# A change to a kernel

A Trainium2 kernel in raw Bass. Each change is traced through the code before it is run; then its result is given, and at the end why.

## The inputs

The reference program's inputs, by name, type and shape:

~~~text
L0_attn_x: float32 [2, 1024, 512]
L0_attn_Wq: float32 [512, 512]
L0_attn_bq: float32 [512]
L0_attn_Wk: float32 [512, 512]
L0_attn_bk: float32 [512]
L0_attn_Wv: float32 [512, 512]
L0_attn_bv: float32 [512]
L0_attn_Wo: float32 [512, 512]
L0_attn_bo: float32 [512]
L0_ffn_gate_w: float32 [1792, 512]
L0_ffn_gate_su: float32 [1792, 4]
L0_ffn_gate_sv: float32 [4, 512]
L0_ffn_up_w: float32 [1792, 512]
L0_ffn_up_su: float32 [1792, 4]
L0_ffn_up_sv: float32 [4, 512]
L0_ffn_down_w: float32 [512, 1792]
L0_ffn_down_su: float32 [512, 4]
L0_ffn_down_sv: float32 [4, 1792]
L1_attn_in_proj_w: float32 [10304, 512]
L1_attn_conv_weight: float32 [6144, 4]
L1_attn_conv_bias: float32 [6144]
L1_attn_dt_bias: float32 [64]
L1_attn_A_log: float32 [64]
L1_attn_D: float32 [64]
L1_attn_norm_weight: float32 [4096]
L1_attn_out_proj_w: float32 [512, 4096]
L1_ffn_w_gate_up: float32 [2752, 512]
L1_ffn_w_down: float32 [512, 1376]
~~~

## The kernel

This version passes the check below. Parts that the changes do not touch are left out, as marked.

~~~python
from contextlib import ExitStack
import concourse.bass as bass
from concourse import mybir
ALU = mybir.AluOpType
ACT = mybir.ActivationFunctionType
AX = mybir.AxisListType
F32 = mybir.dt.float32
F32R = mybir.dt.float32r
BF16 = mybir.dt.bfloat16
B, L, D = 2, 1024, 512
P = 128
TT = L // P
KT = D // P
HALF = 512
EPS = 1e-5
NEG = -1e30
AH, HD = 32, 16
QUAD = 4
NQ = AH // QUAD
VW = HD + 1
# ... lines 21 to 26 left out
GI = HPG * MP
XT = GI // P
CT = XT + 2
UNITS = 2 * MG
CPH = HALF // P
PROJ_AT = [(0, 1), (2,), (3, 4), (5,)]
SPLIT_AT = {1: (0, 1), 2: (2,), 3: (3, 4), 4: (5,)}
W_PER_G = CT + KT + XT
PROJ_PER_B = 2 * CT * MG
START = 1
ATT, PROJ, FFN0, STEPS_DT, MAMBA, FFN1, PHASES = range(7)
POST, PRE = range(2)
def build(nc, x, w_attn, qk_bias, bv, bo, w_ffn0, lr0, lr0_const, w_ffn1,
          w_mamba, w_dt, conv_par, dt_bias, a_log, d_skip, out):
    ctx = ExitStack()
    with ctx:
        def sb(name, shape, dt=F32, stack=ctx):
            return stack.enter_context(nc.sbuf_tensor(name, shape, dt))
        def sem(name):
            return ctx.enter_context(nc.semaphore(name))
        banks = ctx.enter_context(nc.psum_tensor("banks", [P, 8, HALF], F32))
        bank = [banks[:, i, :] for i in range(8)]
        X = sb("X", [P, TT, D])
        Y = sb("Y", [P, TT, D])
# ... lines 51 to 57 left out
        after = sb("after", [P, P])
# ... lines 59 to 68 left out
        with ExitStack() as s:
            xn = sb("xn", [P, 2, D], stack=s)
        with ExitStack() as s:
            V = sb("V", [P, TT, AH, VW], stack=s)
            with ExitStack() as s2:
# ... lines 74 to 77 left out
                wqk_raw = sb("wqk_raw", [P, 2, D], stack=s2)
                wqk_hi = sb("wqk_hi", [P, 2, D], F32R, stack=s2)
                wqk_lo = sb("wqk_lo", [P, 2, D], F32R, stack=s2)
# ... lines 81 to 86 left out
                rsum = sb("rsum", [P, CPH, QUAD], stack=s2)
                with ExitStack() as s3:
                    wv_raw = sb("wv_raw", [P, KT, D], stack=s3)
                    wv_hi = sb("wv_hi", [P, KT, D], F32R, stack=s3)
                    wv_lo = sb("wv_lo", [P, KT, D], F32R, stack=s3)
                    bv_sb = sb("bv_sb", [P, D], stack=s3)
                with ExitStack() as s3:
# ... lines 94 to 100 stand in the diff
            bo_sb = sb("bo_sb", [P, D], stack=s)
        with ExitStack() as s:
            sb("under_xn_2", [P, 2, D], stack=s)
            f_raw = [sb(f"f_raw{i}", [P, 3, D], stack=s) for i in range(2)]
            f_hi = [sb(f"f_hi{i}", [P, 3, D], F32R, stack=s) for i in range(2)]
            f_lo = [sb(f"f_lo{i}", [P, 3, D], F32R, stack=s) for i in range(2)]
            f_lr = [sb(f"f_lr{i}", [RANK, 3 * P], stack=s) for i in range(2)]
            f_lrc = sb("f_lrc", [RANK, 3 * D], stack=s)
# ... lines 109 to 112 left out
        with ExitStack() as s:
# ... lines 114 to 116 left out
            with ExitStack() as s2:
                m_raw = sb("m_raw", [P, 2, D], stack=s2)
                wx_hi = sb("wx_hi", [P, CT, D], F32R, stack=s2)
                wx_lo = sb("wx_lo", [P, CT, D], F32R, stack=s2)
                wg_hi = sb("wg_hi", [P, KT, D], F32R, stack=s2)
                wg_lo = sb("wg_lo", [P, KT, D], F32R, stack=s2)
                wy_hi = sb("wy_hi", [P, XT, D], F32R, stack=s2)
                wy_lo = sb("wy_lo", [P, XT, D], F32R, stack=s2)
                cpar = sb("cpar", [P, CT * (MK + 1) + XT], stack=s2)
# ... lines 126 to 154 left out
                g_th = sb("g_th", [P, GI], stack=s2)
                yv = sb("yv", [P, GI], stack=s2)
                ss = sb("ss", [P, 1], stack=s2)
                rg = sb("rg", [P, 1], stack=s2)
                yn = sb("yn", [P, GI], stack=s2)
                yt_hi = sb("yt_hi", [P, XT, P], F32R, stack=s2)
                yt_lo = sb("yt_lo", [P, XT, P], F32R, stack=s2)
# ... lines 162 to 170 stand in the diff
        wv_in, wv_ready, v_used = sem("wv_in"), sem("wv_ready"), sem("v_used")
        wo_in, wo_ready, at_done, at_hi, at_free, o_done, o_free = (
            sem(n) for n in ("wo_in", "wo_ready", "at_done", "at_hi", "at_free", "o_done", "o_free"))
        wqk_in, wqk_ready, wqk_used = sem("wqk_in"), sem("wqk_ready"), sem("wqk_used")
        ring_done, ring_free = sem("ring_done"), sem("ring_free")
        part_hi_ready, part_lo_ready = sem("part_hi_ready"), sem("part_lo_ready")
        stacked = [sem("stacked0"), sem("stacked1")]
        ones_rows = sem("ones_rows")
        mx_ready, misc_done, misc_free = sem("mx_ready"), sem("misc_done"), sem("misc_free")
        mt_ready, mt_in = sem("mt_ready"), sem("mt_in")
        st_done = [sem("st_done0"), sem("st_done1")]
        exp_done = [sem("exp_done0"), sem("exp_done1")]
        masked = [sem("masked0"), sem("masked1")]
        pv_done, ot_ready, o_zero = sem("pv_done"), sem("ot_ready"), sem("o_zero")
        F = [{n: sem(f"{n}_{i}") for n in (
# ... lines 186 to 188 left out
        dt_w_in, dt_w_ready, dt_mm, dt_sum, dt_soft, dt_a, dt_cs, dt_exp = (
            sem(n) for n in ("dt_w_in", "dt_w_ready", "dt_mm", "dt_sum", "dt_soft", "dt_a", "dt_cs", "dt_exp"))
        m_raw_in = [sem("m_raw_in0"), sem("m_raw_in1")]
        m_hi, m_split, cpar_in = sem("m_hi"), sem("m_split"), sem("cpar_in")
        gt_ready, m_zero = sem("gt_ready"), sem("m_zero")
        proj_done, gate_done = sem("proj_done"), sem("gate_done")
        pre_ready, conv_ready, cth_ready, xbc_ready = (
            sem(n) for n in ("pre_ready", "conv_ready", "cth_ready", "xbc_ready"))
        gate_th, gate_used = sem("gate_th"), sem("gate_used")
        xtr_done, x_tm_ready = sem("xtr_done"), sem("x_tm_ready")
        bc_done, bc_ready = sem("bc_done"), sem("bc_ready")
        au_ready, d_done, decay_ready, m_ready = (sem(n) for n in ("au_ready", "d_done", "decay_ready", "m_ready"))
        pool_x = sem("pool_x")
        inter_done, inter_used, intra_done, y_ready = (
            sem(n) for n in ("inter_done", "inter_used", "intra_done", "y_ready"))
        ss_ready, rg_ready, yn_ready = sem("ss_ready"), sem("rg_ready"), sem("yn_ready")
# ... lines 205 to 211 stand in the diff
        def held(eng, semaphore, value):
            eng.wait_ge(semaphore, value)
            eng.sem_inc(held_waits, 1)
        def leave(eng, b, phase):
            eng.drain().then_inc(phase_end, 1)
        def enter(eng, b, phase):
            held(eng, phase_end, START + b * (5 * PHASES) + 5 * phase)
        STEPS = [(s, j) for s in range(2) for j in range(CPH * (s + 1))]
        PIECES = [(h, i, s, min((i + 1) * P - s * HALF, HALF), s == i // CPH)
                  for h in range(QUAD) for i in range(TT) for s in range(i // CPH + 1)]
        NS, NP = len(STEPS), len(PIECES)
        RING = 4 * (NQ // 2) + TT + NQ * NP
        STACKED = 16 * 6 * QUAD
        AHEAD = 8
# ... lines 226 to 236 stand in the diff
            for _ in range(AHEAD):
                yield "piece", *pieces.pop(0)
            for t in range(NQ):
                for n in range(NS):
                    if n == NS - AHEAD // 4 and t + 1 < NQ:
                        yield "maxima", t + 1
                    for q in range(4):
                        if q < 2:
                            yield "scores", t, n, q
                        elif n > 0:
                            yield "values", t, n - 1, q - 2
                        if pieces:
                            yield "piece", *pieces.pop(0)
                    if n == 1 and t > 0:
                        yield "turn", t - 1, 1
                    if n == 7:
                        yield "turn", t, 0
                    if t % 2 and n < 8 and n % 2 and (t + 3) // 2 < NQ // 2:
                        yield "proj", (t + 3) // 2, n // 2
                for q in range(2):
                    yield "values", t, NS - 1, q
            yield "turn", NQ - 1, 1
        ORDER = list(attention_order())
        def m_uses(last):
            uses = []
            for c in range(TT):
                s = c // CPH
                if not (last and s == 1):
                    uses += [("proj", s * CT + ft) for ft in PROJ_AT[c % CPH]]
                uses.append(("gate", c))
            return uses
        @block.sync
# ... lines 269 to 275 stand in the diff
                        held(sp, wqk_ready, b * 8 + 2 * f)
                        held(sp, part_lo_ready, b * 16 + 4 * f)
                    sp.dma_start(wqk_raw[:], w_attn[KT + 2 * f:KT + 2 * f + 2].rearrange("n p c -> p n c")
                                 ).then_inc(wqk_in, 16)
                    sp.dma_start(qk_b[:], qk_bias[f]).then_inc(wqk_in, 16)
                def stack(t):
                    f, par = t // 2, t % 2
                    held(sp, part_hi_ready, b * 16 + 4 * f + 4)
                    held(sp, part_lo_ready, b * 16 + 4 * f + 4)
                    if t >= 4:
                        held(sp, pv_done, b * (NQ * NS) + (t - 3) * NS)
                    for h in range(QUAD):
                        src = slice(HD * (QUAD * par + h), HD * (QUAD * par + h + 1))
                        for dst, which, parts in ((stack_q[f % 2], 0, (part_hi, part_hi, part_lo)),
                                                  (stack_k[f % 2], 1, (part_hi, part_lo, part_hi))):
                            for r, part in enumerate(parts):
                                at = 64 * par + HD * r
                                sp.dma_start(dst[at:at + HD, h, :].bitcast(F32),
                                             part[src, which, :].bitcast(F32)).then_inc(stacked[par], 16)
                def put_maxima(t):
                    held(sp, mt_ready, b * NQ + t + 1)
                    for r, part in ((0, mt_hi), (1, mt_lo)):
                        at = 64 * (t % 2) + ROWS + r
                        sp.dma_start(stack_q[t // 2 % 2][at:at + 1, :, :].bitcast(F32),
                                     part[:].bitcast(F32)).then_inc(mt_in, 16)
# ... lines 301 to 305 left out
                sp.dma_start(wv_raw[:], w_attn[0:KT].rearrange("n p c -> p n c")).then_inc(wv_in, 16)
# ... lines 307 to 311 left out
                held(sp, v_used, b + 1)
# ... lines 313 to 318 left out
                put_maxima(2)
                load_qk(3)
                stack(4)
                stack(5)
                put_maxima(3)
                put_maxima(4)
                stack(6)
# ... lines 326 to 335 stand in the diff
                    f = F[i]
                    def load(p, par, first):
                        t = p * 2 + par
                        if not first:
                            held(sp, f["w_ready"], (b * n + t) * 3 - 3)
                        sp.dma_start(f_raw[par][:], w[t].rearrange("m p c -> p m c")).then_inc(f[f"raw_in{par}"], 16)
                        if lowrank:
# ... lines 343 to 352 left out
                leave(sp, b, FFN0)
                enter(sp, b, STEPS_DT)
                for dst, src in ((wdt_raw[:], w_dt), (dtb[:], dt_bias), (alog[:], a_log), (dsk[:], d_skip)):
                    sp.dma_start(dst, src).then_inc(dt_w_in, 16)
                leave(sp, b, STEPS_DT)
                def m_load(g, at, use, first=False):
                    if not first:
                        held(sp, m_split, b * (MG * W_PER_G) + use - 1)
# ... lines 361 to 364 left out
                def m_group(g, last):
                    for n in range(CT, W_PER_G):
                        m_load(g, n, g * W_PER_G + n)
                    if not last:
                        for n in range(CT - 1):
                            m_load(g + 1, n, g * W_PER_G + (W_PER_G + n))
                        held(sp, conv_ready, b * PROJ_PER_B + g * (2 * CT) + 2 * CT)
                        held(sp, m_split, b * (MG * W_PER_G) + g * W_PER_G + W_PER_G)
                        sp.dma_start(cpar[:], conv_par[g + 1]).then_inc(cpar_in, 16)
                        m_load(g + 1, CT - 1, g * W_PER_G + (W_PER_G + CT - 1))
                with sp.Fori(0, MG - 1) as g:
                    m_group(g, False)
                m_group(MG - 1, True)
                leave(sp, b, MAMBA)
# ... lines 379 to 387 stand in the diff
            def three(dst, a_hi, a_lo, w_hi, w_lo, kt, first, last):
                pe.matmul(dst, a_hi(kt), w_hi(kt), start=first, stop=False)
                pe.matmul(dst, a_lo(kt), w_hi(kt), start=False, stop=False)
                return pe.matmul(dst, a_hi(kt), w_lo(kt), start=False, stop=last)
            def tokens(dst, i, w_hi, w_lo, cols=None):
                tok = slice(i * P, (i + 1) * P)
                for kt in range(KT):
# ... lines 395 to 397 left out
            def features(dst, w_hi, w_lo, s):
                tok = slice(s * HALF, (s + 1) * HALF)
# ... lines 400 to 413 left out
            def ffn(b, i, n, lowrank):
                f = F[i]
                def factor(p, par, m, first=False):
# ... lines 417 to 420 left out
                    if not (first and m < 2):
                        pe.wait_ge(f["weff"], (b * n + t) * 3 + m - 1)
                    if m < 2:
                        for k in range(KT):
                            r = pe.matmul(dst[:, k * P:(k + 1) * P],
                                          f_lrc[:, m * D + k * P:m * D + (k + 1) * P],
                                          f_lr[par][:, m * P:(m + 1) * P], start=True, stop=True,
                                          skip_group_check=True)
                    else:
                        r = pe.matmul(dst[:], f_lr[par][:, 2 * P:3 * P], f_lrc[:, 2 * D:3 * D],
                                      start=True, stop=True)
                    r.then_inc(f["lr_done"], 1)
                def gate(t, par, s, first=False):
                    if s == 0:
                        pe.wait_ge(f["w_ready"], (b * n + t) * 3 + 1)
                    if not first:
# ... lines 437 to 442 left out
                def down(t, par, i, first=False):
                    if i == 0:
                        pe.wait_ge(f["w_ready"], (b * n + t) * 3 + 3)
                    if i % CPH == 0:
                        pe.wait_ge(f["h_ready"], (b * n + t) * 2 + (i // CPH + 1))
                    for i in (i, i + 1):
                        if not (first and i < 2):
                            pe.wait_ge(f["dn_used"], (b * n + t) * TT + i - 1)
                        tok = slice(i * P, (i + 1) * P)
# ... lines 452 to 454 left out
                def step(p, par, more2, more1, first=False):
                    t = p * 2 + par
                    for q in range(4):
# ... lines 458 to 461 left out
                        down(t, par, 2 * q, first)
# ... lines 463 to 477 left out
            with pe.Fori(0, B) as b:
# ... lines 479 to 483 left out
                for what, *arg in ORDER:
# ... lines 485 to 501 left out
                    elif what == "piece":
# ... lines 503 to 505 left out
                        if n == 0:
                            pe.wait_ge(stacked[t % 2], (b * (NQ // 2) + t // 2 + 1) * STACKED)
# ... lines 508 to 517 left out
                    elif what == "maxima":
                        t, = arg
                        pe.wait_ge(mx_ready, b * NQ + t + 1)
                        pe.wait_ge(misc_free, START + b * (3 * NQ) + misc)
                        pe.transpose(bank[7][0:QUAD * TT, 0:P], mx[:, 0, :], ident[:]).then_inc(misc_done, 1)
                        misc += 1
                    elif what == "scores":
# ... lines 525 to 531 left out
                        if n == 0 and p == 0:
                            pe.wait_ge(mt_in, START + (b * NQ + t + 1) * 32)
                        pe.wait_ge(exp_done[p], START + it)
# ... lines 535 to 541 left out
                    elif what == "values":
# ... lines 543 to 546 left out
                        if j == 0 and p == 0:
                            pe.wait_ge(ot_ready, START + b * (2 * NQ) + 2 * t + s)
                        if j * P >= s * HALF:
                            pe.wait_ge(masked[p], b * (NQ * TT) + (t * TT + j + 1))
                        else:
                            pe.wait_ge(exp_done[p], START + it + 1)
# ... lines 553 to 557 left out
                        if p == 1:
                            r.then_inc(pv_done, 1)
                    elif what == "turn":
                        t, s = arg
                        pe.wait_ge(ot_ready, START + b * (2 * NQ) + 2 * t + s + 1)
                        pe.wait_ge(misc_free, START + b * (3 * NQ) + misc)
# ... lines 564 to 569 left out
                for i in range(TT + 1):
# ... lines 571 to 577 left out
                    if i > 0:
                        if i == 1:
                            pe.wait_ge(wo_ready, b + 1)
# ... lines 581 to 583 left out
                        tokens(bank[(i - 1) % 2][:], i - 1, wo_hi, wo_lo).then_inc(o_done, 1)
# ... lines 585 to 602 left out
                def bank_read(g, at, uses):
                    if at < 2:
                        pe.wait_ge(pre_ready, b * PROJ_PER_B + CT + g * (2 * CT))
                        pe.wait_ge(gate_used, START + (b * MG + g) * TT)
                        return
                    kind, n = uses[at - 2]
                    if kind == "proj":
                        pe.wait_ge(pre_ready, b * PROJ_PER_B + CT + g * (2 * CT) + (n + 1))
                    else:
                        pe.wait_ge(gate_used, START + (b * MG + g) * TT + (n + 1))
                def turn_out(it):
                    pe.wait_ge(yn_ready, START + it + 1)
# ... lines 615 to 617 left out
                def project_out(it):
                    pe.wait_ge(yt_ready, START + it + 1)
# ... lines 620 to 632 left out
                def m_group(g, first, last):
                    uses = m_uses(last)
                    at = 0
                    for c in range(TT):
# ... lines 637 to 641 left out
                        pe.wait_ge(yt_ready, START + (it if start else it - 1))
                        pe.wait_ge(x_tm_ready, START + it)
# ... lines 644 to 654 left out
                        while uses[at][0] == "proj":
# ... lines 656 to 664 left out
                            if not turned:
                                pe.wait_ge(x_tm_ready, START + it + 1)
# ... lines 667 to 670 left out
                        if not turned:
                            pe.wait_ge(x_tm_ready, START + it + 1)
# ... lines 673 to 676 left out
                        tokens(bank[at % 2][:], c, wg_hi, wg_lo).then_inc(gate_done, 1)
# ... lines 678 to 719 left out
        def _(act):
# ... lines 721 to 723 left out
            def normed_y(e):
                for i in range(TT):
                    if i % CPH == 0:
                        act.wait_ge(rstd_ready[POST], e * 2 + i // CPH + 1)
                    act.activation(Y[:, i, :], Y[:, i, :], ACT.Identity, scale=rstd[:, POST, i:i + 1],
                                   bias=shift[:, POST, i:i + 1]).then_inc(y_normed, 1)
            def normed_x(e):
                for i in range(TT + 1):
                    if i < TT:
                        if i % CPH == 0:
                            act.wait_ge(rstd_ready[PRE], e * 2 + i // CPH + 1)
                        if i >= 2:
                            act.wait_ge(xt_done, e * TT + i - 1)
                        act.activation(xn[:, i % 2, :], X[:, i, :], ACT.Identity, scale=rstd[:, PRE, i:i + 1],
                                       bias=shift[:, PRE, i:i + 1]).then_inc(xn_ready, 1)
# ... lines 739 to 759 left out
            with act.Fori(0, B) as b:
# ... lines 761 to 763 left out
                for what, *arg in ORDER:
                    if what == "proj":
                        f, use = arg
                        which, s = use // 2, use % 2
                        if use == 0:
                            act.wait_ge(wqk_in, (b * (NQ // 2) + f + 1) * 32)
                        if use == 0 and f > 0:
                            act.wait_ge(stacked[0], (b * (NQ // 2) + f) * STACKED)
                            act.wait_ge(stacked[1], (b * (NQ // 2) + f) * STACKED)
# ... lines 773 to 776 left out
                    elif what in ("piece", "values_in"):
                        ring += 1
                    elif what == "scores":
# ... lines 780 to 782 left out
                        it = b * (NQ * NS) + (t * NS + n)
                        if p == 0 and (t > 0 or n >= 2):
                            act.wait_ge(pv_done, it - 1)
                        act.wait_ge(st_done[p], it + 1)
                        act.activation(probs[n % 2][:, 2 * p:2 * p + 2, 0:w], banks[:, 2 * p:2 * p + 2, 0:w],
                                       ACT.Exp, scale=1.0 / HD ** 0.5).then_inc(exp_done[p], 1)
                leave(act, b, ATT)
                enter(act, b, PROJ)
# ... lines 791 to 793 left out
                leave(act, b, PROJ)
                normed_y(b * 4 + 0)
                normed_x(b * 4 + 1)
                enter(act, b, FFN0)
                ffn(b, 0, NF0)
                leave(act, b, FFN0)
                normed_y(b * 4 + 1)
                normed_x(b * 4 + 2)
                enter(act, b, STEPS_DT)
                def split_hi(dst, n, g):
                    act.wait_ge(m_raw_in[n % 2], (b * (MG * W_PER_G // 2) + g * (W_PER_G // 2) + n // 2) * 16 + 16)
                    raw = m_raw[:, n % 2, :]
                    if n >= CT + KT:
                        col = CT * (MK + 1) + (n - CT - KT)
                        act.activation(raw, raw, ACT.Copy, scale=cpar[:, col:col + 1])
                        act.drain()
                    act.copy(dst, raw).then_inc(m_hi, 1)
                held(act, cpar_in, (b * MG + 1) * 16)
                for n in range(2):
                    split_hi(wx_hi[:, n, :], n, 0)
# ... lines 814 to 817 left out
                act.drain()
                act.activation(dt_abs[:], dt_abs[:], ACT.Exp, scale=-1.0)
                act.drain()
                act.activation(dt_sp[:], dt_abs[:], ACT.Ln, bias=ones[:, 0:1]).then_inc(dt_soft, 1)
                for n in range(2, CT):
                    split_hi(wx_hi[:, n, :], n, 0)
# ... lines 824 to 827 left out
                leave(act, b, STEPS_DT)
                def before_conv(src, pi, n, s, first=False):
                    ft, par = n % CT, n % 2
                    act.drain()
                    act.wait_ge(proj_done, pi + 1)
                    if not first:
                        act.wait_ge(xbc_ready, pi - 1)
                    act.copy(pre[par][:, 0:MK - 1], carry[:, ft, :] if s else zeros[:, 0:MK - 1])
                    act.copy(pre[par][:, MK - 1:], src)
                    if not s:
                        act.copy(carry[:, ft, :], src[:, HALF - MK + 1:HALF])
                    o = ft * (MK + 1)
                    act.activation(conv[par][:], src, ACT.Identity, scale=cpar[:, o + MK - 1:o + MK],
# ... lines 841 to 847 left out
                    act.copy(yt_hi[:], turned(bank[2])).then_inc(yt_hi_ready, 1)
                def decay_exp(it):
                    act.wait_ge(d_done, START + it + 1)
                    act.wait_ge(intra_done, START + it)
                    act.activation(decay[:].rearrange("p (a h) l -> p a (h l)", a=2), banks[:, 4:6, :], ACT.Exp
                                   ).then_inc(decay_ready, 1)
                def m_group(g, first, last):
# ... lines 855 to 874 stand in the diff
                            if n == CT:
                                held(act, cpar_in, (b * MG + g + 2) * 16)
                            s1 = 1 if n < CT else 0
                            before_conv(bank[at % 2], p0 + n, n, s1)
# ... lines 879 to 884 stand in the diff
                                conv_tanh(p0 + n, n, s1)
                            at += 1
                        if start:
# ... lines 888 to 893 stand in the diff
                        at += 1
                        act.wait_ge(y_ready, START + it + 1)
                        act.activation(bank[7], yv[:], ACT.Square, accum_out=ss[:]).then_inc(ss_ready, 1)
                        if c == 0:
                            act.wait_ge(mo_done, START + it)
                            for k in range(2):
                                split_hi(wy_hi[:, k, :], CT + KT + k, g)
                        if not last:
                            if c == TT - 1:
                                for k in range(2):
                                    split_hi(wg_hi[:, k, :], CT + k, g + 1)
                            for ft in SPLIT_AT.get(c, ()):
                                act.wait_ge(proj_done, b * PROJ_PER_B + g * (2 * CT) + (CT + ft + 1))
                                split_hi(wx_hi[:, ft, :], ft, g + 1)
# ... lines 908 to 913 left out
                for k in range(KT):
                    split_hi(wg_hi[:, k, :], CT + k, 0)
                enter(act, b, MAMBA)
# ... lines 917 to 921 left out
                leave(act, b, MAMBA)
                normed_y(b * 4 + 2)
                normed_x(b * 4 + 3)
                enter(act, b, FFN1)
                ffn(b, 1, NF1)
                leave(act, b, FFN1)
                normed_y(b * 4 + 3)
# ... lines 929 to 935 stand in the diff
                    own = slice(h * CPH, (h + 1) * CPH)
# ... lines 937 to 942 stand in the diff
                        dve.bn_aggr(mv[:, kind, i, :], stats[:, kind, i, :])
                    dve.drain()
                    dve.tensor_scalar(neg_mean[:, kind, own], mv[:, kind, own, 0], -1.0, None, ALU.mult)
                    dve.tensor_scalar(var_eps[:, kind, own], mv[:, kind, own, 1], EPS, None, ALU.add)
                    dve.drain().then_inc(var_ready[kind], 1)
            def norm_lo(e):
# ... lines 949 to 952 left out
            def ffn(b, i, n, lowrank):
# ... lines 954 to 959 left out
                def hidden(t, par, s):
                    it = (b * n + t) * 2 + s
                    dve.drain()
# ... lines 963 to 965 left out
                def hidden_lo(t, par, s):
                    dve.wait_ge(f["hi_done"], (b * n + t) * 2 + s + 1)
                    cols = slice(s * HALF, (s + 1) * HALF)
# ... lines 969 to 988 left out
                for s in range(2):
                    hidden(0, 0, s)
                    dve.drain()
                    hidden_lo(0, 0, s)
                held(dve, f["y_zero"], b + 1)
                with dve.Fori(0, (n - 2) // 2) as p:
                    for par in range(2):
                        step(p, par, True, True)
# ... lines 997 to 1004 stand in the diff
                dve.memset(V[:, :, :, HD:VW], 1.0)
                ring, misc, mx_turned = 0, 0, 0
                for what, *arg in ORDER:
                    if what == "proj":
                        f, use = arg
                        which, cols = use // 2, slice(use % 2 * HALF, (use % 2 + 1) * HALF)
# ... lines 1011 to 1015 left out
                        dve.drain().then_inc(ring_free, 1)
                        ring += 1
                    elif what == "values_in":
# ... lines 1019 to 1025 left out
                        if i == TT - 1:
                            dve.drain().then_inc(v_used, 1)
                        ring += 1
                    elif what == "piece":
                        t, n = arg
                        h, i, s, cols, _ = PIECES[n]
                        if n == 0 and t > 0:
                            dve.wait_ge(misc_done, b * (3 * NQ) + mx_turned)
                        dve.wait_ge(ring_done, b * RING + ring + 1)
                        dve.tensor_reduce(mx[:, s, h * TT + i:h * TT + i + 1], bank[4 + ring % 2][:, 0:cols],
                                          AX.X, ALU.max).then_inc(ring_free, 1)
                        ring += 1
                    elif what == "maxima":
                        t, = arg
                        dve.drain()
                        m0, m1 = (mx[:, q, :].rearrange("p (h i) -> p h i", i=TT)[:, :, CPH:TT] for q in range(2))
# ... lines 1042 to 1044 left out
                        dve.wait_ge(misc_done, b * (3 * NQ) + misc)
                        dve.wait_ge(mt_in, START + (b * NQ + t) * 32)
                        src = bank[7][0:QUAD * TT, 0:P]
                        dve.tensor_scalar(mt_hi[:], src, -1.0, None, ALU.mult)
                        dve.drain()
                        dve.scalar_tensor_tensor(out=mt_lo[:], in0=src, scalar=-1.0, in1=mt_hi[:].bitcast(F32),
                                                 op0=ALU.mult, op1=ALU.subtract
                                                 ).then_inc(mt_ready, 1)
                        dve.drain().then_inc(misc_free, 1)
                    elif what == "values":
                        t, n, p = arg
                        s, j = STEPS[n]
                        if p == 1 and j == CPH * (s + 1) - 1:
                            dve.wait_ge(pv_done, b * (NQ * NS) + (t * NS + n) + 1)
                            dve.tensor_copy(ot[:], bank[6]).then_inc(ot_ready, 1)
                    elif what == "turn":
                        t, s = arg
                        misc += 1
                        dve.wait_ge(misc_done, b * (3 * NQ) + misc)
                        o = bank[7].rearrange("p (k h r) -> p k h r", k=CPH, h=QUAD)
                        dve.reciprocal(rsum[:], o[:, :, :, HD])
                        dve.drain()
                        cols = slice(t * QUAD * HD, (t + 1) * QUAD * HD)
                        dst = Y[:, s * CPH:(s + 1) * CPH, cols].rearrange("p k (h d) -> p k h d", d=HD)
                        dve.tensor_tensor(dst, o[:, :, :, 0:HD],
                                          rsum[:].unsqueeze(3).broadcast_to([P, CPH, QUAD, HD]), ALU.mult
                                          ).then_inc(misc_free, 1)
                leave(dve, b, ATT)
                enter(dve, b, PROJ)
                dve.wait_ge(wo_in, b * 32 + 32)
                for i in range(TT + 1):
                    if i < TT:
                        dve.wait_ge(at_hi, b * TT + i + 1)
                        tok = slice(i * P, (i + 1) * P)
                        dve.tensor_tensor(xlo[:, :, tok], bank[2 + i % 2].rearrange("p (k t) -> p k t", t=P),
                                          xhi[:, :, tok].bitcast(F32), ALU.subtract).then_inc(at_free, 1)
                    if i > 0:
                        dve.wait_ge(o_done, b * TT + i)
                        dve.tensor_tensor(Y[:, i - 1, :], bank[(i - 1) % 2], bo_sb[:], ALU.add).then_inc(o_free, 1)
# ... lines 1084 to 1105 left out
                dve.drain()
                dve.tensor_tensor(a_all[:], dt_sp[:], by_token(neg_a), ALU.mult).then_inc(dt_a, 1)
                dve.tensor_scalar(tab[:, DTH, :, :], dt_sp[:], 0.5, None, ALU.mult)
                dve.drain()
                dve.tensor_copy(a_r[:], a_all[:])
                dve.drain()
# ... lines 1112 to 1118 left out
                def convolve(pi, n):
                    ft, par = n % CT, n % 2
                    dve.wait_ge(pre_ready, pi + 1)
                    for k in range(MK - 1):
# ... lines 1123 to 1126 left out
                        if k < MK - 2:
                            dve.drain()
# ... lines 1129 to 1133 left out
                def masked(it, sm):
# ... lines 1135 to 1138 left out
                    dve.drain()
# ... lines 1140 to 1142 left out
                def turned_lo(it):
                    dve.wait_ge(yt_hi_ready, it + 1)
                    dve.tensor_tensor(yt_lo[:], bank[2].rearrange("p (k t) -> p k t", t=P), yt_hi[:].bitcast(F32),
                                      ALU.subtract).then_inc(yt_ready, 1)
# ... lines 1147 to 1157 left out
                def m_group(g, first, last):
# ... lines 1159 to 1164 left out
                    for c in range(TT):
# ... lines 1166 to 1187 left out
                        dve.scalar_tensor_tensor(out=g_th[:], in0=g_th[:], scalar=1.0, in1=bank[at % 2],
                                                 op0=ALU.add, op1=ALU.mult).then_inc(gate_used, 1)
# ... lines 1190 to 1194 left out
                        dve.drain()
                        dve.wait_ge(intra_done, START + it + 1)
                        dve.tensor_tensor(yv[:], yv[:], bank[7], ALU.add)
                        dve.drain()
# ... lines 1199 to 1211 left out
                        dve.scalar_tensor_tensor(out=yn[:], in0=yv[:], scalar=rg[:], in1=g_th[:],
                                                 op0=ALU.mult, op1=ALU.mult).then_inc(yn_ready, 1)
# ... lines 1214 to 1237 left out
        def _(pool):
# ... lines 1239 to 1243 left out
            pool.drain()
# ... lines 1245 to 1253 left out
            pool.drain()
            pool.tensor_copy(after_r[:], after[:])
            for semaphore in started:
                pool.drain().then_inc(semaphore, START)
            pool.drain().then_inc(consts_ready, 1)
            def split(hi, lo, raw):
                pool.tensor_scalar(hi, raw, 1.0, 1.0, ALU.mult, ALU.mult)
                pool.drain()
                return pool.tensor_tensor(lo, raw, hi.bitcast(F32), ALU.subtract)
            def root(kind, e, h):
                own = slice(h * CPH, (h + 1) * CPH)
                pool.wait_ge(var_ready[kind], e * 2 + h + 1)
                pool.tensor_tensor(rstd[:, kind, own], var_eps[:, kind, own], half_neg[:, 0:CPH], ALU.pow)
                pool.drain()
                pool.tensor_tensor(shift[:, kind, own], neg_mean[:, kind, own], rstd[:, kind, own], ALU.mult
                                   ).then_inc(rstd_ready[kind], 1)
            def add_normed(e, e_next):
                root(POST, e, 0)
                root(POST, e, 1)
                for i in range(TT):
                    pool.wait_ge(y_normed, e * TT + i + 1)
                    pool.tensor_tensor(X[:, i, :], X[:, i, :], Y[:, i, :], ALU.add).then_inc(x_added, 1)
                    if e_next is not None and i == CPH + 1:
                        root(PRE, e_next, 0)
                if e_next is not None:
                    root(PRE, e_next, 1)
                pool.drain()
            def ffn(b, i, n, lowrank):
                f = F[i]
                pool.memset(Y[:], 0.0).then_inc(f["y_zero"], 1)
                def split_tile(p, par, first=False):
                    t = b * n + p * 2 + par
                    for m in range(3):
                        if lowrank:
                            held(pool, f["weff"], t * 3 + (m + 1))
                        elif m == 0:
                            held(pool, f[f"raw_in{par}"], (b * ((n + 1 - par) // 2) + p) * 16 + 16)
                        if not first:
                            if m == 0:
                                held(pool, f["u_done"], t * 2 - 2)
                            if m == 2:
                                held(pool, f["dn_done"], t * TT - TT)
                        split(f_hi[par][:, m, :], f_lo[par][:, m, :], f_raw[par][:, m, :]).then_inc(f["w_ready"], 1)
# ... lines 1297 to 1303 left out
            with pool.Fori(0, B) as b:
                root(PRE, b * 4, 0)
                root(PRE, b * 4, 1)
                enter(pool, b, ATT)
                ring = 0
                for what, *arg in ORDER:
                    if what == "proj":
# ... lines 1311 to 1317 left out
                        held(pool, wqk_in, (b * (NQ // 2) + f + 1) * 32)
                        if f > 0:
                            held(pool, ring_done, b * RING + wqk_last_use)
                        split(wqk_hi[:], wqk_lo[:], wqk_raw[:]).then_inc(wqk_ready, 2)
                    elif what == "values_in":
                        if arg == [0]:
                            held(pool, wv_in, b * 32 + 32)
                            split(wv_hi[:], wv_lo[:], wv_raw[:]).then_inc(wv_ready, 1)
                        ring += 1
                    elif what == "piece":
                        ring += 1
                    elif what == "scores":
                        t, n, p = arg
                        s, j = STEPS[n]
                        if j * P >= s * HALF:
                            held(pool, exp_done[p], START + b * (NQ * NS) + (t * NS + n) + 1)
                            own = probs[n % 2][:, 2 * p:2 * p + 2, 0:P]
# ... lines 1335 to 1344 stand in the diff
                ffn(b, 0, NF0, True)
                leave(pool, b, FFN0)
                add_normed(b * 4 + 1, b * 4 + 2)
                enter(pool, b, STEPS_DT)
                held(pool, dt_w_in, (b + 1) * 64)
                split(wdt_hi[:], wdt_lo[:], wdt_raw[:]).then_inc(dt_w_ready, 1)
                leave(pool, b, STEPS_DT)
# ... lines 1352 to 1355 left out
                def decay_terms(c, it):
                    pool.wait_ge(d_done, START + it)
                    for dst, kind in ((au_hi, AHI), (au_lo, ALO)):
                        r = pool.tensor_tensor(dst[:], upto[:].unsqueeze(1).broadcast_to([P, HPG, P]),
                                               gt[:, kind, c, :].unsqueeze(2).broadcast_to([P, HPG, P]), ALU.mult)
# ... lines 1361 to 1365 left out
                def m_group(g, first, last):
                    sm = (b * MG + g) * (TT - 1)
                    for c in range(TT):
                        it = (b * MG + g) * TT + c
                        pool.wait_ge(x_tm_ready, START + it + 1)
# ... lines 1371 to 1376 left out
                        pool.tensor_tensor(by_head(xd[:]), by_head(x_tm[:]), per_head(gd[:, c // CPH, :]), ALU.mult
                                           ).then_inc(pool_x, 1)
                        if c == 1:
                            for k in range(2, XT):
                                split_lo(wy_hi[:, k, :], wy_lo[:, k, :], CT + KT + k, g)
                        if c == 0 and not first:
                            for k in range(2, KT):
                                split_lo(wg_hi[:, k, :], wg_lo[:, k, :], CT + k, g)
                        if c < TT - 1:
# ... lines 1386 to 1389 left out
                            if c == CPH - 1:
# ... lines 1391 to 1395 left out
                        held(pool, ss_ready, START + it + 1)
                        pool.tensor_scalar(rg[:], ss[:], 4.0 / GI, 4 * EPS, ALU.mult, ALU.add)
                        pool.drain()
                        pool.tensor_tensor(rg[:], rg[:], half_neg[:, 0:1], ALU.pow).then_inc(rg_ready, 1)
                        if c == 0:
                            for k in range(2):
                                split_lo(wy_hi[:, k, :], wy_lo[:, k, :], CT + KT + k, g)
                        if not last:
                            if c == TT - 1:
                                for k in range(2):
                                    split_lo(wg_hi[:, k, :], wg_lo[:, k, :], CT + k, g + 1)
# ... lines 1407 to 1410 left out
                for k in range(KT):
                    split_lo(wg_hi[:, k, :], wg_lo[:, k, :], CT + k, 0)
                enter(pool, b, MAMBA)
                pool.wait_ge(gt_ready, b * (2 * MG) + 1)
                decay_terms(0, b * (MG * TT))
                m_group(0, True, False)
                with pool.Fori(1, MG - 1) as g:
                    m_group(g, False, False)
                m_group(MG - 1, False, True)
                leave(pool, b, MAMBA)
                add_normed(b * 4 + 2, b * 4 + 3)
                enter(pool, b, FFN1)
# ... lines 1423 to 1429 stand in the diff
    from concourse.bass_utils import run_bass_kernel_spmd as run
    a = {k: np.asarray(v) for k, v in inputs.items()}
    def by_out(w):
        n = w.shape[0] // P
        return w.reshape(n, P, KT, P).transpose(0, 3, 2, 1).reshape(n, P, KT * P)
    def by_in(w):
        return w.T.reshape(-1, P, w.shape[0])
# ... lines 1437 to 1441 left out
    qk = np.stack([wq, wk], 1).reshape(2 * KT, P, D)
    arrays = {
        "x": a["L0_attn_x"],
        "w_attn": np.concatenate([by_in(a["L0_attn_Wv"]), qk, by_in(a["L0_attn_Wo"])]),
        "qk_bias": np.stack([a["L0_attn_bq"].reshape(KT, P), a["L0_attn_bk"].reshape(KT, P)], 2),
        "bv": everywhere(a["L0_attn_bv"]),
        "bo": everywhere(a["L0_attn_bo"]),
# ... lines 1449 to 1459 left out
    proj = a["L1_attn_in_proj_w"]
    def channels(v):
        rest = v.shape[1:]
        return np.concatenate([v[:inner].reshape(MG, XT, P, *rest), v[inner:inner + gn].reshape(MG, 1, P, *rest),
                               v[inner + gn:].reshape(MG, 1, P, *rest)], 1)
    xbc_w = channels(proj[inner:2 * inner + 2 * gn])
    arrays["w_mamba"] = np.concatenate([
        by_out(xbc_w.reshape(-1, D)).reshape(MG, CT, P, D),
        proj[:inner].reshape(MG, GI, KT, P).transpose(0, 2, 3, 1),
        a["L1_attn_out_proj_w"].T.reshape(MG, XT, P, D)], 1)
    arrays["w_dt"] = proj[-MH:].T.reshape(KT, P, MH).transpose(1, 0, 2)
    taps = np.concatenate([channels(a["L1_attn_conv_weight"]), channels(a["L1_attn_conv_bias"][:, None])], 3)
    arrays["conv_par"] = np.concatenate([taps.transpose(0, 2, 1, 3).reshape(MG, P, CT * (MK + 1)),
                                         a["L1_attn_norm_weight"].reshape(MG, XT, P).transpose(0, 2, 1)], 2)
# ... lines 1474 to 1478 left out
    for name, v in arrays.items():
        v = np.ascontiguousarray(v)
        feed[f"in_{name}"] = v
        args[name] = nc.dram_tensor(f"in_{name}", v.shape, mybir.dt.from_np(v.dtype), kind="ExternalInput").ap()
    args["out"] = nc.dram_tensor("out_y", (B, L, D), F32, kind="ExternalOutput").ap()
# ... lines 1484 to 1486 left out
~~~

## The check

Each version is built for the chip and then run in the instruction-level simulator with its race detector on. The run must end, and the outputs must be finite and agree with the reference within bounds. A version can fail by a data race, a semaphore race, a deadlock, NaN or inf, wrong values, a read of memory that it has not written, or a refusal by the build. The simulator fills memory that was never written with NaN and refuses most reads of bytes that still belong to an earlier tile. The race detector takes semaphore waits and drains, with what follows from them, as order. Queue order serves between TensorE's matmuls and transposes, except in the row-tile case below; on another engine it does not order a compute instruction's write after an earlier compute instruction's read, whatever the distance. It also counts as data races, when nothing orders them, two engines on one PSUM bank and 32-partition quadrant, reads included; two matmuls from different row tiles of one tiling mode into one bank and quadrant; and two Pool instructions in which different Q7 cores both read or both write the same 16 partitions, the cores being counted from each operand's start partition. A wait on an engine's compute instruction covers its earlier compute instructions. Most reads of SBUF or PSUM bytes last written under another tensor's name are refused, padding included.

## Change 1, to the kernel above

~~~diff
--- before.py
+++ after.py
@@ -94,7 +94,7 @@
                     stack_q.append(sb("stack_q1", [P, QUAD, L], F32R, stack=s3))
                     stack_k.append(sb("stack_k1", [P, QUAD, L], F32R, stack=s3))
         with ExitStack() as s:
-            sb("under_xn_1", [P, 2, D], stack=s)
+            sb("under_values", [P, TT, AH, VW], stack=s)
             wo_raw = sb("wo_raw", [P, KT, D], stack=s)
             wo_hi = sb("wo_hi", [P, KT, D], F32R, stack=s)
             wo_lo = sb("wo_lo", [P, KT, D], F32R, stack=s)
@@ -162,9 +162,8 @@
         consts_ready = sem("consts_ready")
         phase_end = sem("phase_end")
         held_waits = sem("held_waits")
-        x_in = sem("x_in")
-        x_final = sem("x_final")
-        out_done = sem("out_done")
+        x_in = [sem("x_in0"), sem("x_in1")]
+        out_done = [sem("out_done0"), sem("out_done1")]
         var_ready, rstd_ready = [sem("post_var"), sem("pre_var")], [sem("post_rstd"), sem("pre_rstd")]
         y_normed, x_added = sem("y_normed"), sem("x_added")
         xn_ready, xt_done, xt_hi, xt_free = (sem(n) for n in ("xn_ready", "xt_done", "xt_hi", "xt_free"))
@@ -205,7 +204,7 @@
         yt_done, yt_hi_ready, yt_ready, mo_done, mo_used = (
             sem(n) for n in ("yt_done", "yt_hi_ready", "yt_ready", "mo_done", "mo_used"))
         st_mm, state_ready, state_dec = sem("st_mm"), sem("state_ready"), sem("state_dec")
-        started = [phase_end, misc_free, *exp_done, ot_ready, mt_in, gate_used, gate_done, yn_ready, yt_ready, x_tm_ready,
+        started = [*out_done, phase_end, misc_free, *exp_done, ot_ready, mt_in, gate_used, gate_done, yn_ready, yt_ready, x_tm_ready,
                    bc_ready, d_done, decay_ready, pool_x, inter_done, inter_used, intra_done, y_ready, ss_ready,
                    mo_done, mo_used, st_mm]
         block = ctx.enter_context(nc.Block())
@@ -226,11 +225,13 @@
         def attention_order():
             for use in range(4):
                 yield "proj", 0, use
-            for i in range(TT):
+            for i in range(5):
                 yield "values_in", i
             for n in range(NP):
-                if n in (16, 24, 32, 40):
-                    yield "proj", 1, (n - 16) // 8
+                if n in (3, 9, 15):
+                    yield "values_in", 5 + (n - 3) // 6
+                if n in (21, 27, 33, 39):
+                    yield "proj", 1, (n - 21) // 6
                 yield "piece", 0, n
             yield "maxima", 0
             pieces = [(t, n) for t in range(1, NQ) for n in range(NP)]
@@ -269,7 +270,11 @@
         def _(sp):
             sp.wait_ge(consts_ready, 1)
             with sp.Fori(0, B) as b:
-                sp.dma_start(X[:], x[b].rearrange("(t p) d -> p t d", p=P)).then_inc(x_in, 16)
+                for h in range(2):
+                    own = slice(h * CPH, (h + 1) * CPH)
+                    held(sp, out_done[h], START + b * 16)
+                    sp.dma_start(X[:, own, :], x[b].rearrange("(t p) d -> p t d", p=P)[:, own, :]
+                                 ).then_inc(x_in[h], 16)
                 enter(sp, b, ATT)
                 def load_qk(f):
                     if f > 0:
@@ -326,10 +331,11 @@
                 stack(7)
                 for t in range(5, NQ):
                     put_maxima(t)
+                held(sp, pv_done, b * (NQ * NS) + (NQ - 2) * NS)
+                sp.dma_start(wo_raw[:], w_attn[3 * KT:4 * KT].rearrange("n p c -> p n c")).then_inc(wo_in, 16)
+                sp.dma_start(bo_sb[:], bo).then_inc(wo_in, 16)
                 leave(sp, b, ATT)
                 enter(sp, b, PROJ)
-                sp.dma_start(wo_raw[:], w_attn[3 * KT:4 * KT].rearrange("n p c -> p n c")).then_inc(wo_in, 16)
-                sp.dma_start(bo_sb[:], bo).then_inc(wo_in, 16)
                 leave(sp, b, PROJ)
                 enter(sp, b, FFN0)
                 def ffn_loads(i, w, n, lowrank):
@@ -379,9 +385,13 @@
                 enter(sp, b, FFN1)
                 ffn_loads(1, w_ffn1, NF1, False)
                 leave(sp, b, FFN1)
-                held(sp, x_final, b + 1)
-                sp.dma_start(out[b].rearrange("(t p) d -> p t d", p=P), X[:]).then_inc(out_done, 16)
-                held(sp, out_done, b * 16 + 16)
+                for h in range(2):
+                    own = slice(h * CPH, (h + 1) * CPH)
+                    held(sp, x_added, (b * 4 + 3) * TT + (h + 1) * CPH)
+                    sp.dma_start(out[b].rearrange("(t p) d -> p t d", p=P)[:, own, :], X[:, own, :]
+                                 ).then_inc(out_done[h], 16)
+            for h in range(2):
+                sp.wait_ge(out_done[h], START + B * 16)
         @block.tensor
         def _(pe):
             pe.wait_ge(consts_ready, 1)
@@ -855,20 +865,21 @@
                     uses = m_uses(last)
                     at = 0
                     p0 = b * PROJ_PER_B + g * (2 * CT) + CT
+                    def more_splits(c):
+                        if c == 0:
+                            for k in range(2, KT):
+                                split_hi(wg_hi[:, k, :], CT + k, g)
+                        if c == 1:
+                            for k in range(2, XT):
+                                split_hi(wy_hi[:, k, :], CT + KT + k, g)
                     for c in range(TT):
                         it = (b * MG + g) * TT + c
                         start = first and c == 0
                         act.wait_ge(xtr_done, it + 1)
                         act.wait_ge(pool_x, START + it)
                         act.copy(x_tm[:], bank[2]).then_inc(x_tm_ready, 1)
-                        if c == 0 and not first:
-                            for k in range(2, KT):
-                                split_hi(wg_hi[:, k, :], CT + k, g)
                         if not start:
                             decay_exp(it)
-                        if c == 1:
-                            for k in range(2, XT):
-                                split_hi(wy_hi[:, k, :], CT + KT + k, g)
                         turned_yet = start
                         while uses[at][0] == "proj":
                             n = uses[at][1]
@@ -879,6 +890,7 @@
                             if not turned_yet:
                                 turned_hi(it - 1)
                                 turned_yet = True
+                                more_splits(c)
                             if n % CT:
                                 conv_tanh(p0 + (n - 1), n - 1, s1)
                             if n % CT == CT - 1:
@@ -888,6 +900,7 @@
                             decay_exp(it)
                         if not turned_yet:
                             turned_hi(it - 1)
+                            more_splits(c)
                         act.wait_ge(gate_done, START + it + 1)
                         act.wait_ge(yn_ready, START + it)
                         act.activation(g_th[:], bank[at % 2], ACT.Tanh, scale=0.5).then_inc(gate_th, 1)
@@ -929,7 +942,7 @@
         @block.vector
         def _(dve):
             dve.wait_ge(consts_ready, 1)
-            def moments(kind, src, e):
+            def moments(kind, src, e, b=None):
                 dve.drain()
                 for h in range(2):
                     tiles = range(h * CPH, (h + 1) * CPH)
@@ -937,6 +950,8 @@
                     for i in tiles:
                         if kind == PRE and e is not None:
                             dve.wait_ge(x_added, e * TT + i + 1)
+                        if kind == PRE and e is None and i % CPH == 0:
+                            dve.wait_ge(x_in[h], b * 16 + 16)
                         dve.bn_stats(stats[:, kind, i, :], src[:, i, :])
                     dve.drain()
                     for i in tiles:
@@ -997,8 +1012,7 @@
                 for t in range((n - 2) // 2 * 2, n):
                     step(t // 2, t % 2, t + 2 < n, t + 1 < n)
             with dve.Fori(0, B) as b:
-                held(dve, x_in, b * 16 + 16)
-                moments(PRE, X, None)
+                moments(PRE, X, None, b)
                 norm_lo(b * 4)
                 enter(dve, b, ATT)
                 dve.memset(bank[6], 0.0).then_inc(o_zero, 1)
@@ -1335,10 +1349,11 @@
                             pool.affine_select(out=own, in_=own, compare_op=ALU.is_ge, fill=0.0, base=0,
                                                pattern=[[0, 2], [1, P]], channel_multiplier=-1
                                                ).then_inc(masked[p], 1)
+                        if (t, n, p) == (NQ - 1, NS // 2, 0):
+                            held(pool, wo_in, b * 32 + 32)
+                            split(wo_hi[:], wo_lo[:], wo_raw[:]).then_inc(wo_ready, 1)
                 leave(pool, b, ATT)
                 enter(pool, b, PROJ)
-                held(pool, wo_in, b * 32 + 32)
-                split(wo_hi[:], wo_lo[:], wo_raw[:]).then_inc(wo_ready, 1)
                 leave(pool, b, PROJ)
                 add_normed(b * 4 + 0, b * 4 + 1)
                 enter(pool, b, FFN0)
@@ -1423,7 +1438,6 @@
                 ffn(b, 1, NF1, False)
                 leave(pool, b, FFN1)
                 add_normed(b * 4 + 3, None)
-                pool.drain().then_inc(x_final, 1)
 def kernel(**inputs):
     import numpy as np
     import concourse.bacc as bacc
~~~

### Trace

1. Hunks in order.
- `under_values` replaces `under_xn_1`: `wo_raw`, `wo_hi`, `wo_lo` and `bo_sb` move above V's bytes.
- `x_in` and `out_done` become pairs; `x_final` goes; `out_done` joins `started`.
- `attention_order` puts `values_in` 5 to 7 among the pieces and moves proj 1 to 21, 27, 33, 39.
- SP loads X in halves, gated by `out_done[h]`.
- The `wo` and `bo` loads move into ATT behind `pv_done`; the output is stored in halves on `x_added`.
- ACT's late splits become `more_splits`, after `turned_hi`.
- DVE's `moments` waits on `x_in[h]` inside.
- Pool splits `wo` at `(NQ - 1, NS // 2, 0)`; the `x_final` drain goes.

2. Space and place. V is 8·32·17·4 = 17408 bytes per partition, so `under_values` has that size. `wo_raw`, `wo_hi` and `wo_lo` are 8192 each and `bo_sb` is 2048, so the group ends at 44032, well under 208 KiB. `wo` bytes 17408 to 44032 now lie on whatever `s2` allocates first, which is lines 74 to 77, left out. Those lines must hold at least the first `stack_q` and `stack_k`, since only `stack_q1` and `stack_k1` are appended in `s3`; each is 4·1024·4 = 16384 bytes, and two of them cover 32768, more than the 26624 needed.

3. Is the first stack pair dead when `wo_raw` is loaded? SP runs `held(sp, pv_done, b * (NQ * NS) + (NQ - 2) * NS)`. NS is 4 + 8 = 12 and NQ is 8, so b = 0 waits for 72. `pv_done` rises once per (t, n), at p = 1, so 72 means t = 5 is finished. t = 4, 5 are f = 2 in `stack_q[0]`; t = 6, 7 are f = 3 in `stack_q[1]`. All pieces of t = 5 precede "maxima" 5, issued during t = 4. A wait on a PE compute instruction covers its earlier compute instructions, so the reads are ordered. The DMAs that filled the pair were awaited by PE through `stacked`, `ones_rows` and `mt_in`.

4. Could something else living there still be read? The wait also follows `put_maxima(7)`, hence `mt_ready` 8, which follows the t = 7 pieces and their `stacked` wait. So even `part_hi` and `part_lo` would be finished as DMA sources. `probs` or `ot` there would not be; the printed lines do not show them in 74 to 77.

5. Does the Pool split deadlock? It fires once, at t = 7, n = 6, p = 0, where STEPS[6] is (1, 2) and 256 < 512, so no mask is due. It waits `wo_in` 32; SP needs `mt_ready` 8 (maxima 7, issued at t = 6, n = 10) and `pv_done` 72. Neither depends on a Pool instruction after t = 6's masks. Pool then returns for the masks of n = 8 to 11. PE takes `wo_ready` in PROJ and DVE keeps `wo_in` for `bo_sb`; both DMAs must land for 32. `split` drains between hi and lo, and Pool reads `wo_raw` under its own name.

6. The new order. Pieces per t: 4·(4·1 + 4·2) = 48. At n = 3, 9, 15 the index is 5, 6, 7; at 21 to 39, step 6, the proj use is 0 to 3. Eight `values_in` and all projs occur once, so RING = 16 + 8 + 384 holds. PE, ACT, DVE and Pool count `ring` over the same ORDER. A bank is rewritten two uses later behind `ring_free`; the full-row `values_in` and row-tile pieces in banks 4 and 5 are therefore separated by DVE's read.

7. Could `v_used` now hang SP? It fires after `values_in` 7, behind pieces 0 to 15 of t = 0, and piece 0 needs `stack(0)`. SP reaches `held(sp, v_used, b + 1)` after lines 301 to 305 and 307 to 311, left out. If `stack(0)` stood after that wait, SP and PE would wait on each other; under the old order either place would work. The wait guards the bytes that `wv` shares with the second stack pair, and `stack(0)` does not write those, so nothing forces it later. This stays open as the main unseen place. ACT's proj 1 at n = 21 needs `stacked` of t = 0 and 1; if `stack(0)` stands before that wait, `v_used` has already fired at n = 15, so it is not blocked, wherever `stack(1)` stands.

8. X halves. b = 0: `out_done[h]` is 1 from `started`, and SP waits START = 1 after `consts_ready`. Loads raise `x_in[h]` to 16; DVE waits 16 at i = 0 and i = 4. b = 1: SP waits 17, reached only by 1 + 16, the full store. Each semaphore has one DMA in flight, so the warning in the Trainium skill's DMA page about two DMAs filling one count does not bite.

9. Stores: `held(sp, x_added, (b * 4 + 3) * TT + (h + 1) * CPH)` gives 28 and 32 at b = 0, then 60 and 64. e = 3 contributes counts 25 to 32, so half 0 waits for tiles 0 to 3. The increment is on the `tensor_tensor` itself, so it is a completion. While half 0 reloads, Pool touches only half 1.

10. What did `x_final` also protect? At b = 1 DVE rewrites `stats`, `neg_mean` and `var_eps` of PRE. The last Pool reader is `root(PRE, b*4+3)` inside `add_normed(b*4+2, ...)`, before the `x_added` counts that gate the reload. Pool's next `root` writes `rstd` PRE after `y_normed` of e = 3, which ACT issues after `normed_x`. Closed. The last stores are awaited by the two waits of START + 32 after the loop.

11. `more_splits`. For the first group at c = 0, `turned_yet = start` is true, so it is skipped; that keeps the old `not first`. At other c it runs once, either on the first proj trip or before the gate wait. ACT's order of n remains wg 2, 3, then wy 0, 1 at the end of c = 0, then wy 2, 3, as SP loads them. The in-place scaling of wy still reads `cpar` of g: the reload waits for that group's whole `m_split`.

12. Does Pool's earlier wait in `split_lo` now close a cycle? At c = 1 Pool has issued `pool_x` and waits for ACT's hi copy. ACT first needs `d_done` of it (terms made in the previous trip), `proj_done`, `xbc_ready` of an earlier proj, and `yt_done` of it - 1 through `yn_ready` and `rg_ready`, which Pool gave in the previous trip. None needs Pool's later lines. PE's gate reads wg after the projs in `uses`; `project_out` needs `yt_ready`, which follows `turned_hi`. PE's exact `m_split` waits are left out; one ahead of c = 0's projs would hang.

13. WAR on the weights: wg 2, 3 follow `gate_done` of the previous c = 7; wy 2, 3 follow the `mo_done` wait at c = 0. Both still stand before the moved lines.

14. Forecast: no printed line fails. The riskiest new access is `wo_raw` over the first stack pair while attention still runs, closed by `held(sp, pv_done, b * (NQ * NS) + (NQ - 2) * NS)`. The remaining doubt is a hang from the unseen positions of `stack(0)` and the PE's `m_split` waits.

Verdict before the run: it passes the check (chance of passing: 83 in 100).

### Result

The version passed the check.

## Why change 1 passed

A near version failed with a semaphore race:

~~~text
SemaphoreRace: PE (I-4874) increments semaphore 101:phase_end from 6 to 7 and is not ordered after Activation (I-10132)'s wait for it >= 6, which can be met by SP (I-422) (incremented it to 2), SP (I-423) (incremented it to 3), Pool (I-16558) (incremented it to 5), Pool (I-16559) (incremented it to 6) and also by SP (I-422) (incremented it to 2), Pool (I-16558) (incremented it to 5), Pool (I-16559) (incremented it to 6) and this update: on hardware the wait may pass after either.
~~~

From that version to this one:

~~~diff
--- before.py
+++ after.py
@@ -336,4 +336,5 @@
                 sp.dma_start(bo_sb[:], bo).then_inc(wo_in, 16)
                 leave(sp, b, ATT)
+                enter(sp, b, PROJ)
                 leave(sp, b, PROJ)
                 enter(sp, b, FFN0)
@@ -1353,4 +1354,5 @@
                             split(wo_hi[:], wo_lo[:], wo_raw[:]).then_inc(wo_ready, 1)
                 leave(pool, b, ATT)
+                enter(pool, b, PROJ)
                 leave(pool, b, PROJ)
                 add_normed(b * 4 + 0, b * 4 + 1)
~~~

The easiest place to break was the phase count. The change moves SP's `wo` and `bo_sb` loads and Pool's `wo` split into ATT, so both engines have no work left in PROJ. It still keeps `enter(sp, b, PROJ)` and `enter(pool, b, PROJ)`.

Each `leave` adds 1 to `phase_end`. `enter` waits for `START + b * (5 * PHASES) + 5 * phase`, which for b = 0 and PROJ is 1 + 5 = 6: five engines must have left ATT.

The near version lacks both `enter` lines. SP and Pool then leave ATT and PROJ back to back. The message shows SP taking the count to 2 and 3 and Pool to 5 and 6. The step to 4 it does not name. Activation's wait for 6 can thus be met while PE's increment, 6 to 7, is still to come. That PE increment is likely its `leave` of ATT.

With the `enter` lines, no PROJ increment can come before 6, so exactly the five ATT increments meet the wait. The rule comes from the code's counting and from the message. The early `wo` loads, which by step 2's guess lie over the first stack pair, rest on `held(sp, pv_done, b * (NQ * NS) + (NQ - 2) * NS)`.

On a chip. No chip run of this version is shown, and a pass in the simulator leaves that open.

The trace in hindsight. The forecast was right. Steps 3 to 5 decided it for the early `wo` load, and steps 8 to 10 for the X halves. No step tested `phase_end` once PROJ was emptied on SP and Pool, so the near version's risk went unexamined.

Step 9 is false in "While half 0 reloads, Pool touches only half 1": SP issues the reload only after `held(sp, x_added, ...)` for 32 at b = 0, when all eight adds are complete.

Step 7 is false in "behind pieces 0 to 15 of t = 0": at n = 15 `attention_order` yields `values_in` 7 before piece 15, so `v_used` follows only pieces 0 to 14. The doubt about `stack(0)` is the same, since piece 0 is still among them.

Step 2 guesses that lines 74 to 77 hold the first stack pair. Steps 7 and 12 rest on the unseen place of `stack(0)` and on PE's unseen `m_split` waits; the pass settles both hang doubts in the simulator.

To carry over. When a change empties an engine's part of a phase counted on one shared semaphore, check that the engine still waits to enter that phase before it signals leaving it; otherwise its second increment can stand in for another engine's first.
